# A change to a kernel

A Trainium2 kernel in raw Bass. Each change is traced through the code before it is run; then its result is given, and at the end why.

## The inputs

From the reference program:

~~~python
kernel_name = 'mk_flamingo_gated_d2_seqx_r4_1fc200'
~~~

The reference program's inputs, by name, type and shape:

~~~text
x: float32 [32, 256, 256]
ctx_2048: float32 [32, 120, 512]
mask_BxS2_if0: int32 [32, 120]
g_xattn: float32 [2]
g_ffn: float32 [2]
L0_xattn_w_qkv: float32 [768, 256]
L0_xattn_w_proj: float32 [256, 256]
L0_xattn_b_proj: float32 [256]
L0_ffn_weight: float32 [256, 256]
L0_ffn_bias: float32 [256]
L1_xattn_W_in: float32 [256, 256]
L1_xattn_b_in: float32 [256]
L1_xattn_g_res: float32 [256]
L1_xattn_g_init: float32 [512]
L1_ffn_rhs: float32 [256, 256]
~~~

## The kernel

This version passes the check below. Parts that the changes do not touch are left out, as marked.

~~~python
import math
from contextlib import ExitStack
import concourse.bass as bass
from concourse import mybir
F32 = mybir.dt.float32
BF16 = mybir.dt.bfloat16
I32 = mybir.dt.int32
ALU = mybir.AluOpType
ACT = mybir.ActivationFunctionType
AX = mybir.AxisListType
def flamingo_two_layers(
    nc: bass.Bass,
# ... lines 13 to 28 left out
):
    NB, S, C = x.shape
    NP, CC = ctx_2048.shape[1:]
    P = 128
    T = S // P
    KT = C // P
    H = 16
    D = C // H
    HU = H // 2
    KEYS = S + NP
    KEYP = 3 * P
    NKT = KEYP // P
    FC = S + KEYS
    SLOTS = 6
    KR = SLOTS * D
    KM = KR + 3
    VW = 32
    HG = 4
    NG = H // HG
    HS = NG * NKT * 2
    SR = 3
    PR = 8
    assert HS % SR == 0 and HS % PR == 0 and H * T % HS == 8
    SCALE = D ** -0.5
    LN_EPS = 1e-5
    RMS_EPS = 1e-5
    ROUND = 1.5 * 2.0 ** 23
    DT = -math.log(-math.expm1(-0.001))
    BCOEF = math.exp(-0.001)
# ... lines 58 to 64 stand in the diff
        def sb(name, shape, dt=F32):
            return ctx.enter_context(nc.sbuf_tensor(name, shape, dt))
        def ps(name, shape, dt=F32):
            return ctx.enter_context(nc.psum_tensor(name, shape, dt))
        def sem(name):
            return ctx.enter_context(nc.semaphore(name))
        xs = sb("xs", [P, NB, T, C])
# ... lines 72 to 75 left out
        ones2 = sb("ones2", [P, S])
        mhalf = sb("mhalf", [P, NB * T])
        iota_i = sb("iota_i", [P, S], I32)
        iota_s = sb("iota_s", [P, S])
        iota_pi = sb("iota_pi", [P, 1], I32)
        iota_p = sb("iota_p", [P, 1])
        gates = sb("gates", [P, 4])
        tg = sb("tg", [P, 4])
        wqkvT = sb("wqkvT", [P, KT, 3 * C])
        wprojT = sb("wprojT", [P, KT, C])
        winT = sb("winT", [P, KT, C])
# ... lines 87 to 92 left out
        ginit = sb("ginit", [P, C])
# ... lines 94 to 100 left out
        k6 = sb("k6", [P, 4, HU, KEYP], BF16)
        v = sb("v", [P, 2, NKT, H, VW])
        probs = sb("probs", [P, PR, 2 * S])
        cx = sb("cx", [P, 2, CC])
# ... lines 105 to 107 left out
        negp = sb("negp", [P, 2, T, 3, HU], BF16)
        negT = sb("negT", [3 * HU, S], BF16)
        oT = sb("oT", [P, S])
        rcp = sb("rcp", [P, T, 4])
        attn = sb("attn", [P, T, C])
        attnT = sb("attnT", [P, KT, S])
# ... lines 114 to 117 left out
        mv1 = sb("mv1", [P, NB * T, 2])
        mx1 = sb("mx1", [P, NB * T])
        mn1 = sb("mn1", [P, NB * T])
        lens_i = sb("lens_i", [NB, NP], I32)
        lens = sb("lens", [NB, NP])
        ends = sb("ends", [NB, NP])
        endsT = sb("endsT", [P, NB])
# ... lines 125 to 134 stand in the diff
        misc = ps("misc", [P, 512])
        aux = ps("aux", [P, 512])
        stage = probs[:, :, :].rearrange("p r c -> p (r c)")
# ... lines 138 to 140 left out
        st_w0 = stage[:, 10 * C:12 * C].rearrange("p (o c) -> p o c", c=C)
        st_w1 = stage[:, 12 * C:14 * C].rearrange("p (o c) -> p o c", c=C)
        st_tmp = stage[:, 14 * C:16 * C].rearrange("p (o c) -> p o c", c=C)
# ... lines 144 to 149 stand in the diff
        yx = [again((2 + i) * T * C, T * C, "p (t c) -> p t c") for i in range(2)]
        yxT = stage[:, 4 * T * C:5 * T * C].rearrange("p (k r) -> p k r", k=KT)
        y3 = [again((5 + i) * T * C, T * C, "p (t c) -> p t c") for i in range(2)]
# ... lines 153 to 157 left out
        qqT = bparts[:, 4 * T * C:5 * T * C].rearrange("p (k r) -> p k r", k=KT)
        q3T = bparts[:, 5 * T * C:6 * T * C].rearrange("p (k r) -> p k r", k=KT)
        m1_ps = st_ps[0:2]
        m2_ps = [st_ps[2], aux]
# ... lines 162 to 164 left out
        rs1 = sb("rs1", [P, NB * T])
        nm1 = sb("nm1", [P, NB * T])
        am1 = sb("am1", [P, NB * T])
        am2 = sb("am2", [P, NB * T])
# ... lines 169 to 175 left out
        d_x = [sem(f"d_x{i}") for i in range(2)]
        d_cx = [sem(f"d_cx{i}") for i in range(2)]
        d_stack = [sem(f"d_stack{i}") for i in range(4)]
# ... lines 179 to 184 stand in the diff
        s_stat0 = sem("s_stat0")
        s_rn0 = sem("s_rn0")
        s_nrm = sem("s_nrm")
# ... lines 188 to 190 left out
        s_u = sem("s_u")
        s_full = [sem("s_mfull"), sem("s_afull")]
        s_free = [sem("s_mfree"), sem("s_afree")]
# ... lines 194 to 203 left out
        s_plug = sem("s_plug")
# ... lines 205 to 207 left out
        s_vcx = sem("s_vcx")
        s_std = sem("s_std")
        s_glob = sem("s_glob")
        r_yx = sem("r_yx")
        r_y3 = sem("r_y3")
        r_y = sem("r_y")
        r_b0 = sem("r_b0")
        r_q = sem("r_q")
        r_s = sem("r_s")
        r_tq = sem("r_tq")
        r_cq = sem("r_cq")
# ... lines 219 to 225 stand in the diff
        r_x3 = sem("r_x3")
        r_q3 = sem("r_q3")
        r_s3 = sem("r_s3")
# ... lines 229 to 233 left out
        d_in = [sem(f"d_in{i}") for i in range(2)]
# ... lines 235 to 239 left out
        def own_wait(e, semaphore, value):
            e.wait_ge(semaphore, value)
            e.sem_inc(s_waits)
        def live(b):
            return not isinstance(b, int) or 0 <= b < NB
# ... lines 245 to 251 stand in the diff
        def job_no(b, name):
            bank, at = JOBS[name][:2]
            mine = [(u, off) for m, u, _, off in JOBS.values() if m == bank]
# ... lines 255 to 258 left out
        def wait_full(e, b, name):
            e.wait_ge(s_full[JOBS[name][0]], job_no(b, name) + 1)
        def wait_taken(e, b, name):
            e.wait_ge(s_free[JOBS[name][0]], job_no(b, name) + 1)
        def own_wait_full(e, b, name):
            own_wait(e, s_full[JOBS[name][0]], job_no(b, name) + 1)
        def own_wait_taken(e, b, name):
            own_wait(e, s_free[JOBS[name][0]], job_no(b, name) + 1)
# ... lines 267 to 277 stand in the diff
            for b in range(LOOP1, LAST + 1):
                body(b // 2, b % 2)
# ... lines 280 to 286 stand in the diff
            sp.dma_start(st_qkv, w_qkv.rearrange("(o p) c -> p o c", p=P)).then_inc(d_w0, 16)
            sp.dma_start(xs[:, 0, :, :], x_rows[0]).then_inc(d_x[0], 16)
            for dst, src in (
# ... lines 290 to 293 left out
                (ginit[:, :], g_init[0:C].partition_broadcast(P)),
            ):
                sp.dma_start(dst, src).then_inc(d_w0, 16)
            sp.dma_start(cx[0:NP, 0, :], ctx_2048[0]).then_inc(d_cx[0], 16)
            sp.dma_start(xs[:, 1, :, :], x_rows[1]).then_inc(d_x[1], 16)
            for dst, src in (
                (st_w1, w_int8.rearrange("(o p) c -> p o c", p=P)),
# ... lines 301 to 307 stand in the diff
            for k in range(KT):
                sp.dma_start(gres_c[:, k:k + 1], g_res[k * P:(k + 1) * P].rearrange("(p o) -> p o", o=1)).then_inc(d_w, 16)
            sp.dma_start(cx[0:NP, 1, :], ctx_2048[1]).then_inc(d_cx[1], 16)
            def stack(B, par, m):
                r = 2 * par + m
                U = B * 2 + m
                wait(sp, s_st, (U - 3) * (HS // 2))
                for part, steps in ((0, 1), (1, 3), (2, 4)):
                    sp.wait_ge(s_split, U * 4 + steps)
                    for slot in range(SLOTS):
                        rows = slice(slot * D, slot * D + D)
                        if Q_PART[slot] == part:
                            sp.dma_start(q6[rows, r, :, :], parts[:, m, part, 0:S]).then_inc(d_stack[r], 16)
                        if K_PART[slot] == part:
                            sp.dma_start(k6[rows, r, :, 0:KEYS], parts[:, m, part, S:FC]).then_inc(d_stack[r], 16)
            def body(i, par):
                b, opp = i * 2 + par, 1 - par
                if live(b + 5):
# ... lines 326 to 337 stand in the diff
                    stack(b + 2, par, 1)
            iterations(sp, body)
        def pool_attention(pool):
            pool.memset(ident[:, :], 0.0).then_inc(s_const, 1)
            pool.memset(identb[:, :], 0.0).then_inc(s_const, 1)
            pool.wait_ge(s_const, 2)
            for m in (ident, identb):
                pool.affine_select(out=m[:, :], in_=m[:, :], compare_op=ALU.not_equal, fill=1.0, base=0,
                                   pattern=[[-1, P]], channel_multiplier=1).then_inc(s_const, 1)
            pool.memset(ones[:, :], 1.0).then_inc(s_const, 1)
            pool.memset(ones2[:, :], 1.0).then_inc(s_const, 1)
            pool.memset(onesb[:, :], 1.0).then_inc(s_const, 1)
# ... lines 350 to 365 stand in the diff
            pool.memset(v[:, :, :, :, D:D + 1], 1.0).then_inc(s_const, 1)
            pool.wait_ge(s_set_v, 3)
            def body(i, par):
                b, opp = i * 2 + par, 1 - par
                if live(b + 1):
                    B = b + 1
                    c = B * 4
                    own_wait(pool, s_csq, B + 1)
                    pool.tensor_scalar(csq[0:NP, 1:2], csq[0:NP, 0:1], 1.0 / CC, RMS_EPS, ALU.mult, ALU.add).then_inc(s_u, 1)
# ... lines 375 to 385 stand in the diff
                    pool.tensor_scalar(rn0[:, 0, :], mv0[:, :, 1], 1.0, LN_EPS, ALU.mult, ALU.add).then_inc(s_rn0, 1)
                    pool.wait_ge(s_rn0, B * 3 + 1)
                    if live(B - 1):
# ... lines 389 to 391 left out
                    pool.tensor_tensor(rn0[:, 2, :], rn0[:, 1, :], mv0[:, :, 0], ALU.mult).then_inc(s_rn0, 1)
                    pool.wait_ge(s_xn, B * 2 + 2)
                    for t in range(T):
                        pool.tensor_tensor(xs[:, B, t, :], xs[:, B, t, :], bias_p[:, :], ALU.add).then_inc(s_xb, 1)
                if live(b - 1):
                    own_wait(pool, s_x1, (b - 1) * 7 + 4)
                    pool.tensor_scalar(rs[:, :], mvt[:, :, 1], 1.0, LN_EPS, ALU.mult, ALU.add).then_inc(s_std, 1)
                    own_wait(pool, s_std, (b - 1) * 2 + 1)
# ... lines 400 to 417 left out
        def tensor_attention(pe):
            pe.wait_ge(s_const, N_EARLY)
            pe.wait_ge(d_w0, N_W0 * 16)
            for k in range(KT):
                for o in range(3 * C // P):
                    bank, at = (st_ps[k], o) if o < 4 else (st_ps[2], k * 2 + o - 4)
                    mm = pe.transpose(bank[:, at * P:(at + 1) * P], st_qkv[:, o, k * P:(k + 1) * P], ident[:, :])
            mm.then_inc(s_set_pe, 1)
            def setup():
                pe.wait_ge(d_w, N_W * 16)
                for bank, src in ((ms_ps[0], st_proj), (ms_ps[1], st_in), (pv_ps, st_w1)):
                    for k in range(KT):
                        for o in range(C // P):
                            mm = pe.transpose(bank[:, k * C + o * P:k * C + (o + 1) * P], src[:, o, k * P:(k + 1) * P], ident[:, :])
                    mm.then_inc(s_set_pe, 1)
                pe.wait_ge(s_set_v, 8)
                pe.transpose(st_ps[0][0:NP, 0:NB], ends[:, :], ident[0:NB, 0:NB]).then_inc(s_set_pe, 1)
                pe.wait_ge(s_set_v, 12)
                pe.matmul(st_ps[1][:, 0:1], ones[:, :], small[:, 0:1], start=True, stop=True).then_inc(s_set_pe, 1)
                pe.wait_ge(s_set_v, 19)
                for o in range(C // P):
                    mm = pe.matmul(ms_ps[0][:, o * P:(o + 1) * P], ones[:, :], st_tmp[:, o, 0:P], start=True, stop=True)
                mm.then_inc(s_set_pe, 1)
                pe.wait_ge(s_set_v, 25)
                for o in range(C // P):
                    for k in range(KT):
                        pe.transpose(pv_ps[:, :].bitcast(BF16)[:, k * C + o * P:k * C + (o + 1) * P],
                                     w0b[:, o, k * P:(k + 1) * P], identb[:, :])
                        mm = pe.transpose(ms_ps[1][:, :].bitcast(BF16)[:, k * C + o * P:k * C + (o + 1) * P],
# ... lines 447 to 452 stand in the diff
                def scores_t(u):
                    g, k, pair = u // (2 * NKT), u // 2 % NKT, u % 2
# ... lines 455 to 458 left out
                    for j in range(2):
                        h = (g * HG + pair * 2 + j) % HU
                        mm = pe.matmul(st_ps[u % SR][:, j * S:(j + 1) * S], k6[0:KM, r, h, k * P:(k + 1) * P],
                                       q6[0:KM, r, h, :], start=True, stop=True)
                    mm.then_inc(s_st, 1)
                def scores(B, pB, iB, h, t):
                    r = 2 * pB + h // HU
                    if h % HU == 0 and t == 0:
                        pe.wait_ge(d_stack[r], iB * STACK + STACK)
                    wait(pe, s_red, (B * H + h) * T + t - 1)
                    pe.matmul(ms_ps[t][:, 0:KEYS], q6[0:KR, r, h % HU, t * P:(t + 1) * P],
                              k6[0:KR, r, h % HU, 0:KEYS], start=True, stop=True).then_inc(s_ms, 1)
                def attend(B, pB, w):
# ... lines 472 to 477 left out
                    rows = P if k < T else NP
                    for j in range(HG):
                        mm = pe.matmul(pv_ps[VW * j:VW * (j + 1), 0:S], v[0:rows, pB, k, HG * g + j, :],
                                       probs[0:rows, (2 * w + j // 2) % PR, j % 2 * S:(j % 2 + 1) * S],
                                       start=(k == 0), stop=(k == NKT - 1), skip_group_check=True)
                    mm.then_inc(s_pv, 1)
                def make(name, part, off):
                    bank, _, parts_of, _ = JOBS[name]
                    if part == 0:
                        wait(pe, s_free[bank], job_no(b, name))
                    x0, x1 = part // KT, part % KT
                    if name == "xT":
                        pe.wait_ge(s_xn, (b + 3) * 2)
                        for t in range(T):
                            for k in range(KT):
                                mm = pe.transpose(misc[:, k * S + t * P:k * S + (t + 1) * P],
                                                  xn[:, par, t, k * P:(k + 1) * P], ident[:, :])
                    elif name in ("q", "k"):
                        if name == "q" and part == 0:
                            wait_taken(pe, b, "xT")
                        at = (name == "k") * C + x0 * P
                        mm = pe.matmul(misc[:, x0 * S:(x0 + 1) * S], wqkvT[:, x1, at:at + P], xnT[:, par, x1, :],
                                       start=(x1 == 0), stop=(x1 == KT - 1), skip_group_check=True)
                    elif name == "v":
                        mm = pe.matmul(misc[:, x0 * C:(x0 + 1) * C], xnT[:, opp, x1, x0 * P:(x0 + 1) * P],
                                       wqkvT[:, x1, 2 * C:3 * C], start=(x1 == 0), stop=(x1 == KT - 1), skip_group_check=True)
                    elif name == "proj":
                        if part == 0:
                            wait_taken(pe, b, "aT")
                        mm = pe.matmul(misc[:, x0 * C:(x0 + 1) * C], attnT[:, x1, x0 * P:(x0 + 1) * P],
                                       wprojT[:, x1, :], start=(x1 == 0), stop=(x1 == KT - 1), skip_group_check=True)
                    elif name == "kcT":
                        pe.wait_ge(s_cxp, b + 3)
                        for m in range(2):
                            mm = pe.transpose(aux[:, m * P:m * P + NP], cxp[0:NP, m * P:(m + 1) * P], ident[0:NP, 0:NP])
                    elif name in ("neg0", "neg1"):
                        m = int(name[3])
                        pe.wait_ge(s_negc, ((b + off) * 2 + m) * 4 + 4)
                        for t in range(T):
                            mm = pe.transpose(aux[:, :].bitcast(BF16)[0:3 * HU, t * P:(t + 1) * P],
                                              negp[:, m, t, :, :].rearrange("p a h -> p (a h)"), identb[:, :])
                    elif name[0] == "o":
                        g = int(name[1])
                        pe.wait_ge(s_oT, (b + off) * NG + g + 1)
                        for t in range(T):
                            mm = pe.transpose(aux[:, t * P:(t + 1) * P], oT[:, t * P:(t + 1) * P], ident[:, :])
                    elif name == "aT":
                        wait_taken(pe, b, "o3")
                        for t in range(T):
                            for k in range(KT):
                                mm = pe.transpose(aux[:, k * S + t * P:k * S + (t + 1) * P],
                                                  attn[:, t, k * P:(k + 1) * P], ident[:, :])
# ... lines 530 to 541 stand in the diff
                    for nxt, h, t in which:
                        if nxt and live(b + 1):
                            scores(b + 1, opp, i + (par + 1) // 2, h, t)
                        elif not nxt and live(b):
                            scores(b, par, i, h, t)
                for u in range(HS):
# ... lines 548 to 551 left out
                    if u == 1 and live(b - 1):
                        attend(b - 1, opp, NG * NKT - 1)
                    elif u % 2 and u > 1 and live(b):
                        attend(b, par, (u - 3) // 2)
                    for name, (_, at, n, off) in JOBS.items():
# ... lines 557 to 577 stand in the diff
                dve.wait_ge(s_set_v, 5)
                dve.tensor_tensor_scan(ends[:, :], ones[0:NB, 0:NP], lens[:, :], -1.0, ALU.mult, ALU.add).then_inc(s_set_v, 1)
                dve.wait_ge(s_set_v, 6)
                dve.tensor_scalar(lens[:, :], ends[:, :], 0.0, float(S), ALU.is_lt, ALU.mult).then_inc(s_set_v, 1)
                dve.wait_ge(s_set_v, 7)
                dve.tensor_tensor(ends[:, :], ends[:, :], lens[:, :], ALU.add).then_inc(s_set_v, 1)
                dve.wait_ge(s_set_pe, 3)
                dve.tensor_copy(wprojT[:, :, :], ms_ps[0][:, :].rearrange("p (k c) -> p k c", c=C)).then_inc(s_set_v, 1)
                for k in range(KT):
                    ins = dve.tensor_scalar(winT[:, k, :], ms_ps[1][:, k * C:(k + 1) * C], gres_c[:, k:k + 1], None, ALU.mult)
                ins.then_inc(s_set_v, 1)
                dve.wait_ge(s_set_pe, 5)
                dve.tensor_copy(endsT[0:NP, :], st_ps[0][0:NP, 0:NB]).then_inc(s_set_v, 1)
                dve.tensor_reduce(small[:, 0:1], st_w0, AX.XY, ALU.add, apply_absolute_value=True).then_inc(s_set_v, 1)
                dve.wait_ge(s_set_pe, 4)
# ... lines 593 to 603 left out
                for o in range(C // P):
                    ins = dve.tensor_scalar(st_tmp[:, o, 0:P], ident[:, :], small[:, 2 + o:3 + o], None, ALU.mult)
                ins.then_inc(s_set_v, 1)
                for o in range(C // P):
                    ins = dve.tensor_scalar(st_in[:, o, :], w1t[:, o, :], small[:, 4 + o:5 + o], 127.0, ALU.mult, ALU.min)
# ... lines 609 to 622 left out
            def body(i, par):
                b, opp = i * 2 + par, 1 - par
# ... lines 625 to 658 left out
                for u in range(HS):
# ... lines 660 to 700 left out
                    if u == 0 and live(b + 1):
                        if live(b):
                            wait_full(dve, b - 1, "ends")
                        dve.tensor_scalar(hot[0:NP, :], iota_s[0:NP, :], endsT[0:NP, bass.ds(b + 1, 1)], None,
                                          ALU.is_equal).then_inc(s_hot, 1)
                    c = (b + 1) * 5
                    if u == 3 and live(b + 1):
                        wait_full(dve, b, "ends")
                        dve.tensor_scalar(plug[0:NP, 0, :], aux[0:NP, 0:S], 1.0, None, ALU.min).then_inc(s_free[1], 1)
                    if u == 4 and live(b + 1):
                        wait_taken(dve, b, "ends")
                        dve.tensor_tensor_scan(plug[0:NP, 1, :], ones2[0:NP, :], plug[0:NP, 0, :], -1.0, ALU.mult, ALU.add).then_inc(s_plug, 1)
                    if u == 7 and live(b + 1):
                        dve.wait_ge(s_plug, c + 1)
                        dve.tensor_scalar(plug[0:NP, 2, :], plug[0:NP, 1, :], 0.0, float(NP - 1), ALU.max, ALU.min).then_inc(s_plug, 1)
                    if u == 8 and live(b + 1):
                        dve.wait_ge(s_plug, c + 2)
                        if live(b):
# ... lines 719 to 733 stand in the diff
            def setup():
                act.wait_ge(s_set_v, 27)
            def body(i, par):
                b, opp = i * 2 + par, 1 - par
                def exp(u):
                    act.wait_ge(s_st, b * HS + u + 1)
                    wait(act, s_pv, b * (HS // 2) + (u - PR) // 2 + 1)
                    act.activation(probs[:, u % PR, :], st_ps[u % SR][:, :], ACT.Exp).then_inc(s_exp, 1)
                def neg_rows(B, pB, m, waits):
# ... lines 743 to 745 left out
                    act.copy(negT[:, :], aux[:, :].bitcast(BF16)[0:3 * HU, 0:S]).then_inc(s_free[1], 1)
                    own_wait_taken(act, b, f"neg{m}")
                    act.dma_start(q6[KR:KM, 2 * pB + m, :, :], negT[:, :]).then_inc(d_neg[2 * pB + m], 16)
# ... lines 749 to 753 left out
                for u in range(HS):
# ... lines 755 to 776 left out
                    if u == 10 and live(b + 2):
# ... lines 778 to 780 left out
                        for m in range(2):
                            ins = act.copy(cxp[0:NP, m * P:(m + 1) * P].rearrange("p (d h) -> p d h", h=HU),
                                           cx[0:NP, par, m * P:(m + 1) * P].rearrange("p (h d) -> p d h", d=D))
                        ins.then_inc(s_cxp, 1)
                    if u == 12 and live(b + 3):
                        B = b + 3
                        act.wait_ge(s_rn0, B * 3 + 3)
                        act.mul(rn0[:, 3, :], rn0[:, 2, :], -1.0).then_inc(s_nrm, 1)
# ... lines 789 to 791 left out
                        for t in range(T):
                            act.activation(xn[:, opp, t, :], xs[:, B, t, :], ACT.Identity, bias=rn0[:, 3, t:t + 1],
                                           scale=rn0[:, 1, t:t + 1]).then_inc(s_xn, 1)
                    if u == 15 and live(b + 2):
                        wait_full(act, b, "kcT")
                        act.copy(qk[:, :, 2 * S:FC], aux[:, 0:2 * P].rearrange("p (m r) -> p m r", m=2)[:, :, 0:NP]).then_inc(s_free[1], 1)
                    if u == 9 and live(b + 1):
                        act.wait_ge(s_plug, (b + 1) * 5 + 3)
                        act.activation(plug[0:NP, 1, :], plug[0:NP, 3, :], ACT.Exp, scale=-DT).then_inc(s_decay, 1)
# ... lines 801 to 811 stand in the diff
                        wait_full(act, b, "v")
                        if live(b - 1):
                            act.wait_ge(s_pv, b * (HS // 2))
                        act.wait_ge(d_cx[opp], (i + (par + 1) // 2) * 16 + 16)
                        act.copy(v[0:NP, opp, T, :, 0:D], cx[0:NP, opp, C:CC].rearrange("p (h d) -> p h d", d=D)).then_inc(s_vcx, 1)
                        act.wait_ge(s_vcx, b + 2)
# ... lines 818 to 824 stand in the diff
        def row_iterations(e, body):
            for n in range(ROW_PEEL):
                body(n // 2, n % 2)
            with e.Fori(ROW_PEEL // 2, NB // 2) as i:
                body(i, 0)
                body(i, 1)
            for n in range(NB, NB + FINAL):
                body(n // 2, n % 2)
        def half(i, par, off):
            return i + (par - off) // 2, (par - off) % 2
# ... lines 835 to 849 stand in the diff
                    sp.dma_start(out_rows[B], outb[:, q, :, :]).then_inc(d_out[q], 16)
            row_iterations(sp, body)
            for q in d_out:
                sp.wait_ge(q, NB // 2 * 16)
        def pool_rows(pool):
            pool.wait_ge(s_glob, 13)
            def body(i, par):
                n = i * 2 + par
                if live(n - FINAL):
                    B, (h, q) = n - FINAL, half(i, par, FINAL)
# ... lines 860 to 862 left out
                    for t in range(T):
                        pool.tensor_tensor(outb[:, q, t, :], xs[:, B, t, :], prod[q][:, t, :], ALU.add).then_inc(r_out, 1)
                if live(n - ROUND0):
                    B = n - ROUND0
# ... lines 867 to 878 stand in the diff
                        own_wait(pool, r_x2, (n - UPD0 + 1) * 5)
                    if live(n - UPD1):
                        own_wait(pool, r_x3, (n - UPD1 + 1) * 5)
                    if live(n - NORM1):
                        own_wait(pool, r_yx, (n - NORM1 + 1) * T)
                    if live(n - NORM3):
                        own_wait(pool, r_y3, (n - NORM3 + 1) * T)
                    pool.tensor_scalar(rn23[:, 2, 0, :], mv23[:, 0, :, 1], 1.0 + RMS_EPS, RMS_EPS * LN_EPS, ALU.mult, ALU.add).then_inc(r_n, 1)
                    pool.tensor_scalar(rn23[:, 2, 1, :], mv23[:, 1, :, 1], 1.0, LN_EPS, ALU.mult, ALU.add).then_inc(r_n, 1)
                    pool.tensor_scalar(rn23[:, 3, :, :], mv23[:, :, :, 0], -1.0, 0.0, ALU.mult, ALU.add).then_inc(r_n, 1)
# ... lines 889 to 892 left out
                    pool.tensor_tensor(rn23[:, 1, :, :], rn23[:, 0, :, :], rn23[:, 3, :, :], ALU.mult).then_inc(r_n, 1)
            row_iterations(pool, body)
        def tensor_rows(pe):
# ... lines 896 to 900 left out
            def body(i, par):
                n = i * 2 + par
                def transposes(bank, rows, identity, done):
                    for t in range(T):
                        for k in range(KT):
                            mm = pe.transpose(bank[:, k * S + t * P:k * S + (t + 1) * P], rows[:, t, k * P:(k + 1) * P], identity[:, :])
                    mm.then_inc(done, 1)
                def product(bank, rowsT, w, done):
                    for t in range(T):
                        for k in range(KT):
                            mm = pe.matmul(bank[:, t * C:(t + 1) * C], rowsT[:, k, t * P:(t + 1) * P], w[:, k, :],
                                           start=(k == 0), stop=(k == KT - 1))
                    mm.then_inc(done, 1)
                if live(n - MM1):
                    B, q = n - MM1, half(i, par, MM1)[1]
                    pe.wait_ge(r_yx, (B + 1) * T)
                    wait(pe, r_cx, B)
                    transposes(pv_ps, yx[q], ident, r_tx)
                if live(n - MM0):
                    B, q = n - MM0, half(i, par, MM0)[1]
# ... lines 921 to 923 left out
                if live(n - MM2):
                    B, q = n - MM2, half(i, par, MM2)[1]
                    pe.wait_ge(r_s3, B + 1)
                    wait(pe, r_c3, B)
                    transposes(t3_ps, q3[q], identb, r_t3)
                if live(n - MM1):
# ... lines 930 to 936 stand in the diff
                    if live(B - 1):
                        pe.wait_ge(r_x2, (B - 1) * 5 + 1)
                    product(misc, qqT, w0T, r_m0)
                if live(n - MM2):
                    B, q = n - MM2, half(i, par, MM2)[1]
                    pe.wait_ge(r_c3, B + 1)
                    wait(pe, r_p, (B - 1) * T)
                    product(m2_ps[q], q3T, w1q, r_m2)
            row_iterations(pe, body)
        def vector_rows(dve):
            dve.wait_ge(s_x1, NB * 7)
            dve.tensor_scalar(nm1[:, :], mv1[:, :, 0], -1.0, None, ALU.mult).then_inc(s_glob, 1)
            dve.wait_ge(s_glob, 1)
            dve.wait_ge(s_std, NB * 2)
            dve.tensor_tensor(am1[:, :], mx1[:, :], nm1[:, :], ALU.add).then_inc(s_glob, 1)
            dve.scalar_tensor_tensor(am2[:, :], mn1[:, :], -1.0, nm1[:, :], ALU.mult, ALU.subtract).then_inc(s_glob, 1)
# ... lines 953 to 955 left out
            dve.tensor_tensor_reduce(am2[:, :], am2[:, :], rs1[:, :], 1.0, 0.0, ALU.mult, ALU.max, am1[:, 0:1]).then_inc(s_glob, 1)
# ... lines 957 to 959 left out
            dve.tensor_scalar(small[:, 8:9], misc[:, P:P + 1], 1.0 / 127.0, None, ALU.mult).then_inc(s_glob, 1)
            dve.wait_ge(s_glob, 9)
            dve.reciprocal(small[:, 9:10], small[:, 8:9]).then_inc(s_glob, 1)
            dve.scalar_tensor_tensor(small[:, 10:11], small[:, 8:9], small[:, 1:2], tg[:, 2:3], ALU.mult, ALU.mult).then_inc(s_glob, 1)
            dve.wait_ge(s_glob, 11)
            dve.tensor_scalar(am1[:, :], rs1[:, :], small[:, 9:10], None, ALU.mult).then_inc(s_glob, 1)
            dve.wait_ge(s_glob, 12)
# ... lines 967 to 973 stand in the diff
                    if live(B - 2):
                        dve.wait_ge(r_out, (B - 1) * T)
                    for t in range(T):
                        dve.scalar_tensor_tensor(prod[q][:, t, :], m2_ps[q][:, t * C:(t + 1) * C], ls3[:, q, t:t + 1],
                                                 w1s[:, :], ALU.mult, ALU.mult).then_inc(r_p, 1)
                if has_0:
                    B0 = n - UPD0
                    dve.wait_ge(r_m0, B0 + 1)
                    dve.wait_ge(r_b0, (B0 + 1) * T)
                    dve.scalar_tensor_tensor(xs[:, B0, :, :], misc[:, :].rearrange("p (t c) -> p t c", c=C), small[:, 10:11],
                                             xs[:, B0, :, :], ALU.mult, ALU.add).then_inc(r_x2, 1)
# ... lines 985 to 991 stand in the diff
                    Bq, qq_ = n - QUANT, half(i, par, QUANT)[1]
                    cq, y = Bq * 5, y3[qq_]
                    dve.wait_ge(r_y3, (Bq + 1) * T)
                    dve.tensor_reduce(am3[:, 0, :], y, AX.X, ALU.max, apply_absolute_value=True).then_inc(r_q3, 1)
                if has_0:
                    own_wait(dve, r_x2, B0 * 5 + 1)
                    for t in range(T):
                        dve.bn_stats(bn[:, t, :], xs[:, B0, t, :]).then_inc(r_x2, 1)
                if has_q:
                    dve.wait_ge(r_q3, cq + 1)
                    dve.tensor_scalar(ls3[:, qq_, :], am3[:, 0, :], 1e-12, 1.0 / 127.0, ALU.max, ALU.mult).then_inc(r_q3, 1)
                if has_1:
                    own_wait(dve, r_x3, B1 * 5 + 1)
                    for t in range(T):
                        dve.bn_stats(bn1[:, t, :], xs[:, B1, t, :]).then_inc(r_x3, 1)
                if has_q:
                    dve.wait_ge(r_q3, cq + 2)
                    dve.reciprocal(am3[:, 1, :], ls3[:, qq_, :]).then_inc(r_q3, 1)
                if (has_0 or has_1) and (live(n - UPD0 - 1) or live(n - UPD1 - 1)):
                    own_wait(dve, r_n, (n - UPD0) * 5)
                if has_0:
# ... lines 1013 to 1022 stand in the diff
                        dve.bn_aggr(mv23[:, 1, t, :], bn1[:, t, :]).then_inc(r_x3, 1)
                if has_q:
                    dve.wait_ge(r_q3, cq + 3)
                    for t in range(T):
                        ins = dve.tensor_scalar(y[:, t, :], y[:, t, :], am3[:, 1, t:t + 1], 127.0, ALU.mult, ALU.min)
                    ins.then_inc(r_q3, 1)
                if has_q:
                    dve.wait_ge(r_q3, cq + 4)
                    dve.tensor_scalar(y, y, ROUND, ROUND - 127.0, ALU.add, ALU.max).then_inc(r_q3, 1)
            row_iterations(dve, body)
        def scalar_rows(act):
            act.wait_ge(s_glob, 13)
            def body(i, par):
                n = i * 2 + par
                if live(n - MM0):
                    B, q = n - MM0, half(i, par, MM0)[1]
# ... lines 1039 to 1125 left out
~~~

## The check

Each version is built for the chip and then run in the instruction-level simulator with its race detector on. The run must end, and the outputs must be finite and agree with the reference within bounds. A version can fail by a data race, a semaphore race, a deadlock, NaN or inf, wrong values, a read of memory that it has not written, or a refusal by the build. The simulator fills memory that was never written with NaN and refuses most reads of bytes that still belong to an earlier tile. The race detector takes semaphore waits and drains, with what follows from them, as order. Queue order serves between TensorE's matmuls and transposes, except in the row-tile case below; on another engine it does not order a compute instruction's write after an earlier compute instruction's read, whatever the distance. It also counts as data races, when nothing orders them, two engines on one PSUM bank and 32-partition quadrant, reads included; two matmuls from different row tiles of one tiling mode into one bank and quadrant; and two Pool instructions in which different Q7 cores both read or both write the same 16 partitions, the cores being counted from each operand's start partition. A wait on an engine's compute instruction covers its earlier compute instructions. Most reads of SBUF or PSUM bytes last written under another tensor's name are refused, padding included.

## Change 1, to the kernel above

~~~diff
--- before.py
+++ after.py
@@ -58,7 +58,8 @@
     assert (S, C, T, KT) == (256, 256, 2, 2) and NP <= P and CC == 2 * C
     Q_PART = [0, 0, 1, 1, 0, 2]
     K_PART = [0, 1, 0, 1, 2, 0]
-    dep_dram = nc.dram_tensor("depooled", (NB, P, T, C), F32, kind="Internal").ap()
+    powers_dram = nc.dram_tensor("powers", (NB, NP, S), F32, kind="Internal").ap()
+    input_dram = nc.dram_tensor("recurrence_input", (NB, NP, C), F32, kind="Internal").ap()
     x_rows = x.rearrange("b (t p) c -> b p t c", p=P)
     out_rows = out.rearrange("b (t p) c -> b p t c", p=P)
     with ExitStack() as ctx:
@@ -125,10 +126,9 @@
         endw = sb("endw", [P, NB])
         hot = sb("hot", [P, S], BF16)
         plug = sb("plug", [P, 4, S])
-        gath = sb("gath", [P, S])
+        gath = sb("gath", [P, 2, S])
         csq = sb("csq", [P, 3])
-        u_in = sb("u_in", [P, C])
-        dep = sb("dep", [P, 2, T, C])
+        u_in = sb("u_in", [P, 2, C])
         st_ps = [ps(f"st_ps{i}", [P, 512]) for i in range(SR)]
         ms_ps = [ps(f"ms_ps{i}", [P, 512]) for i in range(2)]
         pv_ps = ps("pv_ps", [P, 512])
@@ -144,6 +144,9 @@
         st_b = attn[:, :, :].bitcast(BF16).rearrange("p t c -> p (t c)")
         w0b = st_b[:, 0:2 * C].rearrange("p (o c) -> p o c", c=C)
         w1b = st_b[:, 2 * C:4 * C].rearrange("p (o c) -> p o c", c=C)
+        k6_ones = k6[KR:KM, :, :, :].rearrange("p r h k -> p (r h k)").bitcast(F32)
+        KON = 4 * HU * KEYP // 2
+        ONES_PAIR = 1.0 + 0x3F80 * 2.0 ** -23
         def again(lo, n, shape):
             return stage[:, lo:lo + n].rearrange(shape, t=T, c=C)
         yq = [again(i * T * C, T * C, "p (t c) -> p t c") for i in range(2)]
@@ -179,6 +182,7 @@
         d_neg = [sem(f"d_neg{i}") for i in range(4)]
         d_dep = [sem(f"d_dep{i}") for i in range(2)]
         s_const = sem("s_const")
+        s_k6 = sem("s_k6")
         s_set_pe = sem("s_set_pe")
         s_set_v = sem("s_set_v")
         s_set_a = sem("s_set_a")
@@ -219,7 +223,6 @@
         r_m0 = sem("r_m0")
         r_x2 = sem("r_x2")
         r_n = sem("r_n")
-        r_dep = sem("r_dep")
         r_tx = sem("r_tx")
         r_cx = sem("r_cx")
         r_m1 = sem("r_m1")
@@ -245,7 +248,7 @@
         JOBS = {
             "xT": (0, 0, 1, 2), "q": (0, 2, 4, 2), "proj": (0, 8, 4, -1), "k": (0, 13, 4, 2), "v": (0, 18, 4, 1),
             "ends": (1, 2, 1, 1), "o3": (1, 4, 1, -1), "aT": (1, 6, 1, -1), "neg1": (1, 8, 1, 0), "o0": (1, 10, 1, 0),
-            "dep": (1, 12, 1, 1), "kcT": (1, 14, 1, 2), "o1": (1, 16, 1, 0), "neg0": (1, 20, 1, 1), "o2": (1, 22, 1, 0),
+            "kcT": (1, 14, 1, 2), "o1": (1, 16, 1, 0), "neg0": (1, 20, 1, 1), "o2": (1, 22, 1, 0),
         }
         FIRST, LAST = -3, NB
         LOOP0, LOOP1 = 2, NB - 6
@@ -267,11 +270,11 @@
         def maxima_of(u):
             for j in range(H * T * u // HS, H * T * (u + 1) // HS):
                 yield (0, 12 + j // T, j % T) if j < 4 * T else (1, j // T - 4, j % T)
-        def iterations(e, body, setup=None):
+        def iterations(e, body, setup={}):
             for b in range(FIRST, LOOP0):
                 body(b // 2, b % 2)
-                if setup and b == -2:
-                    setup()
+                if b in setup:
+                    setup[b]()
             with e.Fori(LOOP0 // 2, LOOP1 // 2) as i:
                 body(i, 0)
                 body(i, 1)
@@ -280,7 +283,7 @@
         N_CONST = 21
         N_EARLY = 17
         N_W0 = 6
-        N_W = 8
+        N_W = 9
         STACK = 2 * SLOTS * 16
         block = ctx.enter_context(nc.Block())
         def sync_attention(sp):
@@ -301,7 +304,8 @@
                 (st_w0, w_ternary.rearrange("(o p) c -> p o c", p=P)),
                 (st_proj, w_proj.rearrange("(o p) c -> p o c", p=P)),
                 (st_in, w_in.rearrange("(o p) c -> p o c", p=P)),
-                (u_in[NP:NP + 1, :], b_in.rearrange("(o c) -> o c", o=1)),
+                (u_in[NP:NP + 1, 0, :], b_in.rearrange("(o c) -> o c", o=1)),
+                (u_in[NP:NP + 1, 1, :], b_in.rearrange("(o c) -> o c", o=1)),
                 (lens_i[:, :], patch_lens),
             ):
                 sp.dma_start(dst, src).then_inc(d_w, 16)
@@ -326,12 +330,14 @@
                     sp.wait_ge(s_stat0, (b + 4) * 4)
                     sp.dma_start(xs[:, b + 5, :, :], x_rows[b + 5]).then_inc(d_x[opp], 16)
                 if live(b + 1):
-                    wait_taken(sp, b, "dep")
-                    sp.dma_start(dep_dram[b + 1], dep[:, opp, :, :]).then_inc(d_dep[opp], 16)
+                    own_wait(sp, s_plug, (b + 1) * 5 + 5)
+                    sp.dma_start(powers_dram[b + 1], gath[0:NP, opp, :]).then_inc(d_dep[opp], 16)
+                    own_wait(sp, s_u, (b + 1) * 4 + 4)
+                    sp.dma_start(input_dram[b + 1], u_in[0:NP, opp, :]).then_inc(d_dep[opp], 16)
                 if live(b + 2):
                     stack(b + 2, par, 0)
                 if live(b + 3) and live(b + 1):
-                    sp.wait_ge(s_vcx, b + 2)
+                    own_wait(sp, s_vcx, b + 2)
                     sp.wait_ge(s_u, (b + 1) * 4 + 3)
                     sp.dma_start(cx[0:NP, opp, :], ctx_2048[b + 3]).then_inc(d_cx[opp], 16)
                 if live(b + 2):
@@ -350,16 +356,16 @@
             for c, value in enumerate((128.0 - ROUND, -ROUND, -128.0)):
                 pool.memset(cst[:, c:c + 1], value).then_inc(s_const, 1)
             pool.memset(mv23[:, :, :, :], 1.0).then_inc(s_const, 1)
-            pool.memset(gath[:, :], 1.0).then_inc(s_const, 1)
+            pool.memset(gath[:, :, :], 1.0).then_inc(s_const, 1)
             pool.memset(mhalf[:, :], -0.5).then_inc(s_const, 1)
             pool.iota(iota_i[:, :], pattern=[[1, S]], base=0, channel_multiplier=0).then_inc(s_const, 1)
             pool.iota(iota_pi[:, :], pattern=[[0, 1]], base=0, channel_multiplier=1).then_inc(s_const, 1)
             pool.wait_ge(s_const, 15)
             pool.tensor_copy(iota_s[:, :], iota_i[:, :]).then_inc(s_const, 1)
             pool.tensor_copy(iota_p[:, :], iota_pi[:, :]).then_inc(s_const, 1)
-            pool.memset(k6[:, :, :, KEYS:KEYP], 0.0).then_inc(s_const, 1)
+            pool.memset(k6[0:KR, :, :, KEYS:KEYP], 0.0).then_inc(s_const, 1)
             pool.wait_ge(s_const, 18)
-            pool.memset(k6[KR:KM, :, :, :], 1.0).then_inc(s_const, 1)
+            pool.memset(k6_ones[:, KON // 2:], ONES_PAIR).then_inc(s_const, 1)
             pool.wait_ge(s_const, 19)
             pool.memset(v[:, :, :, :, D:VW], 0.0).then_inc(s_const, 1)
             pool.wait_ge(s_const, 20)
@@ -375,11 +381,11 @@
                     pool.wait_ge(s_u, c + 1)
                     pool.tensor_tensor(csq[0:NP, 2:3], csq[0:NP, 1:2], mhalf[0:NP, 0:1], ALU.pow).then_inc(s_u, 1)
                     own_wait(pool, s_u, c + 2)
-                    if live(B - 1):
-                        own_wait_full(pool, b - 1, "dep")
-                    pool.tensor_scalar(u_in[0:NP, :], cx[0:NP, opp, 0:C], 0.0, csq[0:NP, 2:3], ALU.add, ALU.mult).then_inc(s_u, 1)
+                    if live(b - 1):
+                        own_wait(pool, d_dep[opp], (i + (par - 1) // 2) * 32 + 32)
+                    pool.tensor_scalar(u_in[0:NP, opp, :], cx[0:NP, opp, 0:C], 0.0, csq[0:NP, 2:3], ALU.add, ALU.mult).then_inc(s_u, 1)
                     pool.wait_ge(s_u, c + 3)
-                    pool.tensor_tensor(u_in[0:NP, :], u_in[0:NP, :], ginit[0:NP, :], ALU.mult).then_inc(s_u, 1)
+                    pool.tensor_tensor(u_in[0:NP, opp, :], u_in[0:NP, opp, :], ginit[0:NP, :], ALU.mult).then_inc(s_u, 1)
                 if live(b + 3):
                     B = b + 3
                     own_wait(pool, s_stat0, (B + 1) * 4)
@@ -447,6 +453,7 @@
                                           w1b[:, o, k * P:(k + 1) * P], identb[:, :])
                 mm.then_inc(s_set_pe, 1)
                 pe.wait_ge(s_set_v, 27)
+                pe.wait_ge(s_k6, 1)
                 pe.wait_ge(s_const, N_CONST)
             def body(i, par):
                 b, opp = i * 2 + par, 1 - par
@@ -530,12 +537,6 @@
                     elif name == "ends":
                         pe.wait_ge(s_hot, b + 2)
                         mm = pe.matmul(aux[0:NP, 0:S], onesb[0:NP, 0:NP], hot[0:NP, :], start=True, stop=True)
-                    elif name == "dep":
-                        pe.wait_ge(s_plug, (b + 1) * 5 + 5)
-                        pe.wait_ge(s_u, (b + 1) * 4 + 4)
-                        for t in range(T):
-                            mm = pe.matmul(aux[:, t * C:(t + 1) * C], gath[0:NP + 1, t * P:(t + 1) * P], u_in[0:NP + 1, :],
-                                           start=True, stop=True)
                     if part == parts_of - 1:
                         mm.then_inc(s_full[bank], 1)
                 def all_scores(which):
@@ -557,21 +558,23 @@
                         if at <= u < at + n and live(b + off):
                             make(name, u - at, off)
                     all_scores(others)
-            iterations(pe, body, setup)
+            iterations(pe, body, {-2: setup})
         def vector_attention(dve):
+            dve.memset(k6_ones[:, 0:KON // 2], ONES_PAIR).then_inc(s_k6, 1)
             dve.wait_ge(d_w0, N_W0 * 16)
             dve.wait_ge(s_const, N_EARLY)
             dve.wait_ge(s_set_a, 1)
             for vec, gate in ((bias_p, 0), (bias_0, 2)):
                 dve.tensor_scalar(vec[:, :], vec[:, :], tg[:, gate:gate + 1], None, ALU.mult).then_inc(s_set_v, 1)
             dve.tensor_scalar(ginit[:, :], ginit[:, :], BCOEF, None, ALU.mult).then_inc(s_set_v, 1)
-            dve.wait_ge(s_set_pe, 1)
-            for k in range(KT):
-                for a in range(4):
-                    dve.tensor_copy(wqkvT[:, k, a * P:(a + 1) * P].rearrange("p (d h) -> p d h", h=HU),
-                                    st_ps[k][:, a * P:(a + 1) * P].rearrange("p (h d) -> p d h", d=D))
-                ins = dve.tensor_copy(wqkvT[:, k, 2 * C:], st_ps[2][:, k * C:(k + 1) * C])
-            ins.then_inc(s_set_v, 1)
+            def weights_qkv():
+                dve.wait_ge(s_set_pe, 1)
+                for k in range(KT):
+                    for a in range(4):
+                        dve.tensor_copy(wqkvT[:, k, a * P:(a + 1) * P].rearrange("p (d h) -> p d h", h=HU),
+                                        st_ps[k][:, a * P:(a + 1) * P].rearrange("p (h d) -> p d h", d=D))
+                    ins = dve.tensor_copy(wqkvT[:, k, 2 * C:], st_ps[2][:, k * C:(k + 1) * C])
+                ins.then_inc(s_set_v, 1)
             def setup():
                 dve.wait_ge(d_w, N_W * 16)
                 dve.tensor_copy(lens[:, :], lens_i[:, :]).then_inc(s_set_v, 1)
@@ -719,15 +722,15 @@
                             dve.wait_ge(s_decay, b + 1)
                         dve.tensor_scalar(plug[0:NP, 3, :], plug[0:NP, 2, :], iota_p[0:NP, :], 0.0, ALU.subtract, ALU.max).then_inc(s_plug, 1)
                     if u == 9 and live(b + 1):
-                        if live(b):
-                            wait_full(dve, b - 1, "dep")
-                        dve.tensor_scalar(gath[0:NP, :], plug[0:NP, 2, :], iota_p[0:NP, :], None, ALU.is_ge).then_inc(s_plug, 1)
+                        if live(b - 1):
+                            dve.wait_ge(d_dep[opp], (i + (par - 1) // 2) * 32 + 32)
+                        dve.tensor_scalar(gath[0:NP, opp, :], plug[0:NP, 2, :], iota_p[0:NP, :], None, ALU.is_ge).then_inc(s_plug, 1)
                     if u == 10 and live(b + 1):
                         dve.wait_ge(s_plug, c + 4)
                         dve.wait_ge(s_decay, b + 2)
-                        dve.tensor_tensor(gath[0:NP, :], gath[0:NP, :], plug[0:NP, 1, :], ALU.mult).then_inc(s_plug, 1)
+                        dve.tensor_tensor(gath[0:NP, opp, :], gath[0:NP, opp, :], plug[0:NP, 1, :], ALU.mult).then_inc(s_plug, 1)
                     maxima(others)
-            iterations(dve, body, setup)
+            iterations(dve, body, {-3: weights_qkv, -2: setup})
         def scalar_attention(act):
             act.wait_ge(d_w0, N_W0 * 16)
             act.activation(tg[:, :], gates[:, :], ACT.Tanh).then_inc(s_set_a, 1)
@@ -801,11 +804,6 @@
                     if u == 17 and live(b + 2):
                         wait_full(act, b, "k")
                         act.copy(qk[:, :, S:2 * S], misc[:, :].rearrange("p (m r) -> p m r", m=2)).then_inc(s_free[0], 1)
-                    if u == 13 and live(b + 1):
-                        wait_full(act, b, "dep")
-                        if live(b - 1):
-                            act.wait_ge(d_dep[opp], (i + (par - 1) // 2) * 16 + 16)
-                        act.mul(dep[:, opp, :, :], aux[:, :].rearrange("p (t c) -> p t c", c=C), tg[:, 1:2]).then_inc(s_free[1], 1)
                     if u == 21 and live(b + 1):
                         neg_rows(b + 1, opp, 0, live(b))
                     if u == 22 and live(b + 1):
@@ -818,7 +816,7 @@
                         act.copy(v[:, opp, 0:T, :, 0:D], misc[:, :].rearrange("p (t h d) -> p t h d", t=T, d=D)).then_inc(s_free[0], 1)
                     if live(b):
                         exp(u)
-            iterations(act, body, setup)
+            iterations(act, body, {-2: setup})
         ROUND0, MM0, UPD0, NORM1, MM1, UPD1, NORM3, QUANT, MM2, SCALED, FINAL = 1, 2, 3, 4, 5, 6, 7, 8, 9, 10, 11
         ROW_PEEL = 12
         LOAD = 4
@@ -835,15 +833,16 @@
         tq_ps = ms_ps[0][:, :].bitcast(BF16)
         t3_ps = ms_ps[1][:, :].bitcast(BF16)
         def sync_rows(sp):
-            sp.wait_ge(d_dep[0], NB // 2 * 16)
-            sp.wait_ge(d_dep[1], NB // 2 * 16)
+            for q in d_dep:
+                sp.wait_ge(q, NB // 2 * 32)
             def body(i, par):
                 n = i * 2 + par
                 if live(n - LOAD):
                     B, q = n - LOAD, half(i, par, LOAD)[1]
                     if live(B - 2):
-                        sp.wait_ge(r_dep, (B - 1) * T)
-                    sp.dma_start(dep[:, q, :, :], dep_dram[B]).then_inc(d_in[q], 16)
+                        own_wait(sp, r_m1, B - 1)
+                    sp.dma_start(gath[0:NP, q, :], powers_dram[B]).then_inc(d_in[q], 16)
+                    sp.dma_start(u_in[0:NP, q, :], input_dram[B]).then_inc(d_in[q], 16)
                 if live(n - FINAL):
                     B, q = n - FINAL, half(i, par, FINAL)[1]
                     sp.wait_ge(r_out, (B + 1) * T)
@@ -867,12 +866,8 @@
                     pool.wait_ge(r_y, (B + 1) * T)
                     for t in range(T):
                         pool.tensor_tensor(xs[:, B, t, :], xs[:, B, t, :], bias_0[:, :], ALU.add).then_inc(r_b0, 1)
-                if live(n - MM1):
-                    B, (h, q) = n - MM1, half(i, par, MM1)
-                    own_wait(pool, r_yx, (B + 1) * T)
-                    own_wait(pool, d_in[q], h * 16 + 16)
-                    for t in range(T):
-                        pool.tensor_tensor(xs[:, B, t, :], xs[:, B, t, :], dep[:, q, t, :], ALU.add).then_inc(r_dep, 1)
+                    q = half(i, par, ROUND0)[1]
+                    pool.tensor_scalar(yq[q], yq[q], ROUND, ROUND + 127.0, ALU.add, ALU.min).then_inc(r_q, 1)
                 if live(n - UPD0) or live(n - UPD1):
                     c = (n - UPD0) * 5
                     if live(n - UPD0):
@@ -930,7 +925,14 @@
                     B, q = n - MM1, half(i, par, MM1)[1]
                     pe.wait_ge(r_cx, B + 1)
                     wait(pe, r_x3, (B - 1) * 5)
-                    product(m1_ps[q], yxT, winT, r_m1)
+                    pe.wait_ge(d_in[q], half(i, par, MM1)[0] * 32 + 32)
+                    for t in range(T):
+                        for k in range(KT):
+                            pe.matmul(m1_ps[q][:, t * C:(t + 1) * C], yxT[:, k, t * P:(t + 1) * P], winT[:, k, :],
+                                      start=(k == 0), stop=False)
+                        mm = pe.matmul(m1_ps[q][:, t * C:(t + 1) * C], gath[0:NP + 1, q, t * P:(t + 1) * P],
+                                       u_in[0:NP + 1, q, :], start=False, stop=True)
+                    mm.then_inc(r_m1, 1)
                 if live(n - MM0):
                     B = n - MM0
                     pe.wait_ge(r_cq, B + 1)
@@ -967,7 +969,7 @@
             dve.tensor_tensor(nm1[:, :], nm1[:, :], am1[:, :], ALU.mult).then_inc(s_glob, 1)
             def body(i, par):
                 n = i * 2 + par
-                has_0, has_1, has_q, has_r = live(n - UPD0), live(n - UPD1), live(n - QUANT), live(n - ROUND0)
+                has_0, has_1, has_q = live(n - UPD0), live(n - UPD1), live(n - QUANT)
                 if live(n - SCALED):
                     B, q = n - SCALED, half(i, par, SCALED)[1]
                     dve.wait_ge(r_m2, B + 1)
@@ -985,7 +987,6 @@
                 if has_1:
                     B1, q1 = n - UPD1, half(i, par, UPD1)[1]
                     dve.wait_ge(r_m1, B1 + 1)
-                    dve.wait_ge(r_dep, (B1 + 1) * T)
                     dve.scalar_tensor_tensor(xs[:, B1, :, :], m1_ps[q1][:, :].rearrange("p (t c) -> p t c", c=C), tg[:, 1:2],
                                              xs[:, B1, :, :], ALU.mult, ALU.add).then_inc(r_x3, 1)
                 if has_q:
@@ -1013,10 +1014,6 @@
                     own_wait(dve, r_x2, B0 * 5 + 3)
                     for t in range(T):
                         dve.bn_aggr(mv23[:, 0, t, :], bn[:, t, :]).then_inc(r_x2, 1)
-                if has_r:
-                    B, q = n - ROUND0, half(i, par, ROUND0)[1]
-                    dve.wait_ge(r_y, (B + 1) * T)
-                    dve.tensor_scalar(yq[q], yq[q], ROUND, ROUND + 127.0, ALU.add, ALU.min).then_inc(r_q, 1)
                 if has_1:
                     own_wait(dve, r_x3, B1 * 5 + 3)
                     for t in range(T):
~~~

### Trace

1. Hunks in order.
   - DRAM: `dep_dram` becomes `powers_dram` (NB,NP,S) and `input_dram` (NB,NP,C).
   - SBUF: `gath` and `u_in` gain a parity dimension and `dep` goes.
   - `k6_ones` is an F32 view of k6 rows KR:KM; `s_k6` is new and `r_dep` goes.
   - Job "dep" leaves the aux bank; `setup` becomes a dict; N_W is 9.
   - SP stores gath and u_in on d_dep, 32 per batch.
   - Pool and DVE fill their parts of k6, gath and u_in.
   - PE waits s_k6; `weights_qkv` moves behind body(-3) on DVE; ACT loses the dep evacuation.
   - Row phase: SP loads gath and u_in (d_in, 32 per batch), Pool rounds yq (r_q), PE adds the gath product to m1, and DVE loses the rounding and the r_dep wait.

2. Space. `dep` frees 2·2·256·4 = 4096 bytes; gath and u_in add 1024 each. The net is a saving. One semaphore is added and one removed.

3. k6 ones. KR = 6·16 = 96 and KM = 99. The free extent is 4·8·384 = 12288 bf16, or 6144 words, which equals KON. DVE fills 0:3072, Pool 3072:6144. The bits of `1.0 + 0x3F80 * 2.0 ** -23` are 0x3F803F80, exact in fp32 and two bf16 ones. Start partition 96 is a quadrant start. Does the zero memset overlap? It now stops at row 96, so no two Pool memsets share a partition there. The old zero-then-one order is no longer needed, because the pad columns of rows 96-98 end as ones either way. The first KM read is in scores_t at b = 0, and PE has passed `pe.wait_ge(s_k6, 1)` and `N_CONST` behind body(-2). No Pool instruction that increments s_const was added or removed, so the s_const count of 21 holds.

4. N_W. The loop has st_w1, st_w0, st_proj, st_in, two u_in rows and lens: 7. With KT = 2 gres_c loads it is 9. Row NP of both u_in halves is therefore present before PE leaves its setup, and row NP of gath is 1.0 from `gath[:, :, :]`.

5. `weights_qkv`. s_set_v is 3 after ginit, 4 behind body(-3), and 5 after lens, so `dve.wait_ge(s_set_v, 5)` still counts right. Can this deadlock? On the printed lines PE makes no job in body(-3), since the largest offset is 2 and b+2 = -1 is not live; Pool waits only for 3. The first q job is in body(-2), behind this copy in DVE order. Its guard on wqkvT is in left-out lines; an explicit count of 4 would still be met. PE next writes st_ps behind s_set_v 8, which covers the reads of all three banks.

6. d_dep in the attention loop. Batch B = b+1 uses parity opp, and the reuse must wait for B-2, a count of (B//2)·32. For b = 1 (i=0, par=1): `(0 + 0)*32+32` = 32, B = 2, right. For b = 2 (i=1, par=0): (1-1)·32+32 = 32, B = 3, right. A middle b = 7 (i=3, par=1): 128, B = 8, right. At the last, b = NB-2, the same arithmetic holds. Could the new batch's powers store help meet Pool's wait? That store waits s_plug 5, and DVE reaches it only after its own d_dep wait, so the level was already met by B-2's two stores.

7. SP sources. `own_wait(sp, s_plug, (b + 1) * 5 + 5)` is the multiply into gath, and s_u (b+1)·4+4 is the in-place ginit multiply. Both producers are complete before their stores. Neither producer in b waits on an SP action later than body(b-1), so no cycle forms.

8. Waits that left with "dep". Formerly the aux chain ordered plug[1]'s multiply read at u = 10 before the next scan write at u = 4. DVE queue order does not order that write after the read, so is it now open? `wait_taken(dve, b, "ends")` waits for DVE's own plug[0] instruction at u = 3, which follows the earlier multiply and covers it. plug[0]: its scan read is covered by the s_plug c+1 wait. plug[2]: its last read is covered by the c+4 wait. plug[3]: ACT's read is covered by s_decay. ACT's plug[1] write waits (b+1)·5+3, past the previous batch's 5. These are all ordered.

9. Other users of the lost ACT and PE waits. The cx reload still waits s_vcx and s_u directly. The stack writes still wait s_st and s_split. The writer of csq[:, 0:1] and qk's readers are left out; nothing printed shows a dependence on the dep chain. `job_no` builds its list from JOBS, so the numbering of the remaining aux jobs is derived; its body is partly left out. Each printed aux consumer still increments s_free[1] once.

10. Row loads. SP waits NB//2·32 on both d_dep, so every DRAM write has landed and gath and u_in are no longer read by the stores. Load B at n = B+4 waits r_m1 ≥ B-1, which is product B-2, the last reader of that half. PE: n = 5 (i=2, par=1) gives half = (0, 0), a wait of 32; n = 6 gives (0, 1), 32; n = 7 gives (1, 0), 64. The last, n = NB+4, gives half (NB//2-1, 1) and NB//2·32. The next load on that semaphore follows r_m1, so it cannot meet the wait early. The wait for 32 covers both DMAs, as the full count is needed per the Trainium skill's DMA page.

11. The m1 group. Per t: k=0 with start, k=1, then gath with start=False, on the same 256 columns. t = 1's start clears the bank's bits only after t = 0 is complete; data stay, per the Trainium skill's PSUM page. All four operands are fp32 and start at partition 0; contraction is NP+1, as in the removed dep matmul. Mixing 128 rows with fewer in one group also occurs in `attend` with rows = NP; these are not different row tiles of one mode, since both start at row 0.

12. Values. The old result was x + tg1·dep + tg1·m1; the new one is x + tg1·(m1 + dep). NORM1 read xs before the old addition too, so nothing else sees the difference.

13. UPD1 without r_dep. DVE writes xs[B1] after r_m1. The PE work behind it waited r_yx, so ACT's reads of xs are finished, and r_yx follows from the statistics of the same batch.

14. Rounding on Pool. `pool.wait_ge(r_y, (B + 1) * T)` stands ahead in the same block; q is B's parity; the operands are SBUF and fp32. r_q still rises once per batch, from one engine. DVE's lost r_y wait: UPD0's xs write still waits r_b0, which follows r_y. The r_q consumer is left out; it receives the signal no later in the dependency order than before, so Pool's move adds no cycle.

15. Weighing. No fault follows from the printed lines. The riskiest new access is the reuse of gath and u_in halves, closed by the d_dep wait of 32 per batch and in the row phase by `own_wait(sp, r_m1, B - 1)`. What remains is an ordering in left-out lines that rested on the dep job, which would be a data race. The forecast is that the version will pass.

Verdict before the run: it passes the check (chance of passing: 77 in 100).

### Result

The version failed with a data race.

~~~text
RaceCondition: Single-core race (core 0)
READ(wqkvT) without proper synchronization with prior op WRITE(wqkvT) which is DVE instruction #9, but this READ is only synchronized with DVE instructions through #8.
Prior Instruction I-5890 : DVE TensorCopy wait:S[s_set_pe]>=1 out=[dt.float32@wqkvT_set:[[1536, 128], [1, 128]]] in=[dt.float32@st_ps0_set:[[512, 128], [1, 16], [16, 8]]] 
Current Instruction I-2093 :  PE Matmult wait:S[s_mfree]>=1 out=[dt.float32@misc_set:[[512, 128], [1, 256]]] in=[dt.float32@xnT_set:[[1024, 128], [1, 256]], dt.float32@wqkvT_set:[[1536, 128], [1, 128]]] start_tensor_calc=True stop_tensor_calc=False tile_size=(128, 128) tile_position=(0, 0) 
~~~

## Trying a fix

A PE matmul reads `wqkvT` while its known order covers DVE only through #8; the write is DVE #9. Recounted: DVE's `k6_ones` memset, two bias scalings and `ginit` make four instructions, body(-3) likely adds four statistics instructions for batch 0, and the first copy of `weights_qkv` is #9. Formerly the copies stood before body(-3), so the statistics chain through Pool's `rn0` and ACT's `xn` to PE ordered them too. `{-3: weights_qkv, -2: setup}` moved them behind that chain, and job "q" waits only `s_mfree` >= 1. PE needs a wait for `s_set_v` 4, the copies' own count, before body(-2). Behind PE's body(-3) it runs once and also covers "k" and "v"; inside `make` it would be repeated.

~~~diff
--- before.py
+++ after.py
@@ -559,5 +559,5 @@
                             make(name, u - at, off)
                     all_scores(others)
-            iterations(pe, body, {-2: setup})
+            iterations(pe, body, {-3: lambda: pe.wait_ge(s_set_v, 4), -2: setup})
         def vector_attention(dve):
             dve.memset(k6_ones[:, 0:KON // 2], ONES_PAIR).then_inc(s_k6, 1)
~~~

Count 4 is reached only by the last weight copy, so every later PE read of `wqkvT` is ordered. The fifth increment follows on DVE itself. No deadlock should arise: the copies need `s_set_pe` 1, signalled earlier, and PE makes no job in body(-3). No space or count changes. The remaining risk is another fault hidden by this early stop, in left-out lines around the removed "dep" job or Pool's rounding. Chance of passing: 82 in 100.

The patched version passed the check.

The pass confirms that a direct wait for `s_set_v` 4 orders PE's reads of `wqkvT`; the patched version was not run on a chip. The patch cures the fault. It gives up one overlap, since the first xT transposes now also wait for the copies. "inside `make` it would be repeated" holds only without a condition: a wait in the q branch, limited to the first batch, would serve and leave xT free. The count of statistics instructions rests on left-out lines.

## Why change 1 failed

A wait on an engine's compute instruction covers that engine's earlier compute instructions, and nothing later; this is the check's rule. Before the change the wqkvT copies were protected only because they preceded the statistics of batch 0, through `own_wait(pool, s_stat0, (B + 1) * 4)`, s_rn0, s_xn and the xT job.

The Trainium skill's architecture overview calls unsynchronised concurrent access to one memory a real hazard, so a chip could multiply by unwritten weights (not run).

The trace in hindsight. Step 5 went wrong. It tested deadlock and the s_set_v count, then assumed that the "guard on wqkvT is in left-out lines; an explicit count of 4 would still be met". The run shows that no such guard covered the copies. The q branch is printed: `if name == "q" and part == 0:` with only `wait_taken(pe, b, "xT")`, followed by the matmul. PE's first printed wait on s_set_v is for 8, in setup, which runs after body(-2).

The question to put was what had ordered this read before the move. Following xT back through `pe.wait_ge(s_xn, (b + 3) * 2)` leads to DVE work of body(-3), which the moved copies no longer precede. The same step noticed that q starts in body(-2) "behind this copy in DVE order", but DVE order does not bind PE.

The verdict in step 15 inherited this gap.

To carry over. When a change moves a write later on its own engine, find the exact wait that each first reader on another engine relies on. If it waits for an instruction that used to follow the write and now precedes it, that order is lost, and the change is safe only if another wait covers the write.
